# A change to a kernel

A Trainium2 kernel in raw Bass. Each change is traced through the code before it is run; then its result is given, and at the end why.

## The inputs

From the reference program:

~~~python
kernel_name = 'mk_recurrent_d2_jaxref_r8_0a98ec'
~~~

The reference program's inputs, by name, type and shape:

~~~text
L0_attn_x: float32 [4, 512, 256]
L0_attn_wq: float32 [256, 2048]
L0_attn_wk: float32 [256, 512]
L0_attn_wv: float32 [256, 64]
L0_attn_wo: float32 [256, 256]
L0_ffn_w_gate_up: float32 [2048, 256]
L0_ffn_w_proj: float32 [256, 1024]
L1_attn_Wq: float32 [256, 256]
L1_attn_bq: float32 [256]
L1_attn_Wk: float32 [256, 256]
L1_attn_bk: float32 [256]
L1_attn_Wv: float32 [256, 256]
L1_attn_bv: float32 [256]
L1_attn_Wo: float32 [256, 256]
L1_attn_bo: float32 [256]
L1_ffn_W0: float32 [1024, 256]
L1_ffn_bias0: float32 [1024]
L1_ffn_W1: float32 [256, 1024]
L1_ffn_bias1: float32 [256]
~~~

## The kernel

This version passes the check below. Parts that the changes do not touch are left out, as marked.

~~~python
import numpy as np
import concourse.bass as bass
from concourse import mybir
from contextlib import ExitStack
F32 = mybir.dt.float32
F32R = mybir.dt.float32r
BF16 = mybir.dt.bfloat16
F16 = mybir.dt.float16
ALU = mybir.AluOpType
ACT = mybir.ActivationFunctionType
AX = mybir.AxisListType
P = 128
B, SEQ, DIM = 4, 512, 256
TT = SEQ // P
DC = DIM // P
EPS = 1e-5
NH, NKV, DQK, DV = 16, 4, 128, 16
REP = NH // NKV
WIN, FRONT = 64, 32
SCALE0 = 1.0 / float(np.sqrt(np.float32(DQK)))
QT = 32
NT = P // QT
# ... lines 23 to 25 left out
SLOT = 32
DVE1 = DV + 1
HID = 1024
HC = HID // P
GS = 64
EPS_RMS = float(np.finfo(np.float32).eps)
HD = 16
# ... lines 33 to 44 stand in the diff
    def __init__(self, sem, per):
        self.sem, self.per = sem, per
    def at(self, b, count):
        return b * self.per + count
def misc_jobs(b):
    jobs = []
    for s in range(NKV * TT):
# ... lines 52 to 59 stand in the diff
    order = [(0, name) for name in front + [("v0",)]]
    for b in range(B):
        following = [(b + 1, name) for name in front] if b + 1 < B else []
# ... lines 63 to 69 stand in the diff
        if name[0] in PLACED:
            bank[b, name] = PLACED[name[0]][name[-1] % len(PLACED[name[0]])]
# ... lines 72 to 74 left out
    before, last = {}, {}
    for job in order:
# ... lines 77 to 82 stand in the diff
def ffn_at(b, s):
    per_unit = FFN_LATER if b else FFN_FIRST
    n = sum(per_unit[:s])
# ... lines 86 to 91 left out
def build(nc, A, out):
    ctx = ExitStack()
    with ctx:
        def sb(name, shape, dt=F32):
            return ctx.enter_context(nc.sbuf_tensor(name, shape, dt))
        def sem(name):
            return ctx.enter_context(nc.semaphore(name))
        def sig(name, per):
            return Signal(sem(name), per)
# ... lines 101 to 104 left out
        wpT = sb("wpT", [P, HC, DIM])
        w1q_sb = sb("w1q_sb", [P, DC, DIM])
        w1k_sb = sb("w1k_sb", [P, DC, DIM])
        w1v_sb = sb("w1v_sb", [P, DC, DIM])
# ... lines 109 to 115 stand in the diff
        b1_bc = sb("b1_bc", [P, DIM])
        cos_sb = sb("cos_sb", [P, SEQ])
        sin_sb = sb("sin_sb", [P, SEQ])
# ... lines 119 to 124 left out
        X = sb("X", [P, 2, TT, DIM])
        xnT = sb("xnT", [P, DC, SEQ])
        xnT_hi = sb("xnT_hi", [P, DC, SEQ], F32R)
        xnT_lo = sb("xnT_lo", [P, DC, SEQ], F32R)
# ... lines 129 to 132 left out
        H = sb("H", [P, HC, SEQ])
        th = sb("th", [P, 2, SEQ])
        H16 = H[:, :, :].bitcast(F16)
        V0 = sb("V0", [P, TT, NKV * DVE1])
        VW = sb("VW", [P, NWIN, NKV * DVE1])
# ... lines 138 to 147 stand in the diff
        KT_AT, Q_AT, SW_AT, KW_AT, SM_AT, PT_AT = 0, 1024, 5120, 6144, 7680, 8704
# ... lines 149 to 151 left out
        def cut(at, *dims):
            n = int(np.prod(dims))
            names = "abcd"[:len(dims)]
            v = region[:, at:at + n]
            if len(dims) == 1:
                return v
            return v.rearrange(f"p ({' '.join(names)}) -> p {' '.join(names)}",
                               **{c: d for c, d in zip(names, dims)})
# ... lines 160 to 168 left out
        sq = cut(SQ_AT, 2, SEQ)
        F = cut(SQ_AT, TT, DIM)
        TE0 = cut(KT_AT, TT, DIM)
        P1 = cut(0, 8, SEQ)
        Tn = cut(4096, 2, HD, GH * (S16 // 2))
        Y = cut(7680, 2, SEQ)
# ... lines 175 to 182 stand in the diff
        PG = PIECE // GS
        TERN_ORDER = [0, 4, 2, 1, 5, 3]
        x_slot1 = X[:, 1, :, :].rearrange("p t d -> p (t d)")
# ... lines 186 to 193 left out
        small = H[:, HC - 1, :]
        tsum = [small[:, 0 + 40 * i:0 + 40 * i + PG] for i in range(NPIECE)]
        tthr = [small[:, 16 + 40 * i:16 + 40 * i + PG] for i in range(NPIECE)]
        tscl = [small[:, 32 + 40 * i:32 + 40 * i + PG // 2].bitcast(BF16) for i in range(NPIECE)]
# ... lines 198 to 204 stand in the diff
        at = {job: n for n, job in enumerate(order)}
# ... lines 206 to 216 stand in the diff
        L0T = NKV * TT
        t_full = sig("t_full", L0T + L1S)
# ... lines 219 to 226 stand in the diff
        tables_loaded = sem("tables_loaded")
# ... lines 228 to 231 left out
        const_set = sem("const_set")
# ... lines 233 to 238 left out
        xnT_ready = sig("xnT_ready", 2 * DC)
# ... lines 240 to 261 left out
        sg_step = sig("sg_step", 2 * TT)
# ... lines 263 to 277 stand in the diff
        wt_full, wt_freed = sem("wt_full"), sem("wt_freed")
# ... lines 279 to 281 left out
        tern_step = [sem("tern_dve"), sem("tern_pool")]
# ... lines 283 to 289 stand in the diff
                "xt": lambda: [(xlo_ready, n + 1)],
                "xh": lambda: [(xnT_ready, DC + n + 1)],
# ... lines 292 to 294 left out
                "gate": lambda: [(gate_done, n + 1)],
# ... lines 296 to 305 stand in the diff
        def misc(b, name):
            return misc_bank[bank_of[b, name]]
        def misc_take(pe, b, name):
            if before[b, name]:
                b0, earlier = before[b, name]
                for signal, count in released(earlier):
                    pe.wait_ge(signal.sem, signal.at(b0, count))
        def misc_done(ins, name):
            ins.then_inc(misc_full, 1)
        def misc_wait(eng, b, name):
            eng.wait_ge(misc_full, at[b, name] + 1)
# ... lines 317 to 323 left out
        TURN_UNITS = (3, 6)
# ... lines 325 to 332 left out
        def _(sp):
            def load_x(b):
                if b == 1:
                    sp.wait_ge(f_part, 2 * N_F)
                if b >= 2:
                    sp.wait_ge(out_stored[b % 2].sem, out_stored[b % 2].at(b // 2, 0))
                sp.dma_start(X[:, b % 2], A["x"][b].rearrange("(t p) d -> p t d", p=P))\
                    .then_inc(x_loaded[b % 2].sem, 16)
            def load_wrope(b, r):
                if r >= 5:
                    sp.wait_ge(cos_done.sem, cos_done.at(b, r - 4))
                elif b:
# ... lines 345 to 381 stand in the diff
            def load_windows(b):
                sp.wait_ge(v0_stored.sem, v0_stored.at(b, 16))
                for k in range(SPAN // QT):
                    src = v_rows[WIN + k * QT:WIN + k * QT + NWIN * QT].rearrange("(n p) d -> p n d", p=QT)
                    sp.dma_start(VW[k * QT:(k + 1) * QT, :, :], src).then_inc(vw_loaded.sem, 16)
                front = v_rows[0:FRONT].unsqueeze(1).broadcast_to([FRONT, NWIN, NKV * DVE1])
                sp.dma_start(VW[SPAN:P, :, :], front).then_inc(vw_loaded.sem, 16)
            def store(b, t):
                sp.wait_ge(x2_ready.sem, x2_ready.at(b, t + 1))
                sp.dma_start(out[b, t * P:(t + 1) * P, :], X[:, b % 2, t, :])\
                    .then_inc(out_stored[b % 2].sem, 16)
            def load_piece(n):
                i, rows = TERN_ORDER[n], PIECE // DIM
                if n >= 4:
                    sp.wait_ge(tern_act, 3 * (0 if n == 4 else 2) + 1)
# ... lines 397 to 402 left out
            def load_ffn1(n):
                if n == 0:
                    sp.wait_ge(tern_act, 3 * 4 + 1)
                else:
                    sp.wait_ge(f_part, 2 * n)
# ... lines 408 to 422 left out
            for b in range(B):
# ... lines 424 to 439 left out
                if b + 1 < B:
# ... lines 441 to 450 stand in the diff
                store(B - 1, t)
            for k in range(2):
                sp.wait_ge(out_stored[k].sem, out_stored[k].at(B // 2, 0))
        @block.gpsimd
        def _(pool):
            def chunks(ap):
                return ap.rearrange("(c p) n -> p c n", p=P)
            def rotate(b, r):
                g, i = r // 5, r % 5
                dst = rotated(g, i)
# ... lines 461 to 504 left out
            for b in range(B):
# ... lines 506 to 509 left out
                if b == 0:
                    for dst, src in ((w1q_sb, "w1q"), (w1k_sb, "w1k"), (w1v_sb, "w1v")):
                        pool.dma_start(dst[:, :, :], chunks(A[src])).then_inc(w1_loaded, 16)
# ... lines 513 to 529 left out
        def _(act):
            act.dma_start(ident[:, :], A["ident"]).then_inc(ident_loaded, 16)
            for dst, src in ((cos_sb, "cos"), (sin_sb, "sin")):
# ... lines 533 to 539 stand in the diff
            act.dma_start(wo0_sb[:, :, :], A["wo0"].rearrange("(c p) n -> p c n", p=P)).then_inc(w_loaded, 16)
            def prepare(n):
                i = TERN_ORDER[n]
                own = i >= NGU
                act.wait_ge(tern_loaded[i], 16)
                if turn(i):
                    act.wait_ge(tern_ready[own], turn(i))
                nc.scalar.activation(tern_w[own], tern_raw[i], ACT.Copy).then_inc(tern_act, 1)
                act.wait_ge(tern_act, 3 * n + 1)
                nc.scalar.activation(tern_a[own], tern_w[own], ACT.Abs).then_inc(tern_act, 1)
                nc.scalar.activation(tern_s[own], tern_w[own], ACT.Sign).then_inc(tern_act, 1)
            prepare(0)
            prepare(1)
            def turned_weights(k):
# ... lines 554 to 556 left out
                if n < 8:
                    dst = wguT[:, n % 2, (n // 2) * 512:(n // 2) * 512 + 512]
# ... lines 559 to 562 left out
                nc.scalar.activation(dst, src, ACT.Copy).then_inc(wt_freed, 1)
# ... lines 564 to 593 left out
            def key_windows(b, g):
                act.wait_ge(rope_done.sem, rope_done.at(b, 5 * g + 1))
                if g:
                    act.wait_ge(s_full.sem, s_full.at(b, TT * g))
                keys = kT[:, g % 2, :]
                for k in range(SPAN // QT):
                    src = keys[:, WIN + k * QT:WIN + k * QT + NWIN * QT].rearrange("p (n j) -> p n j", j=QT)
                    nc.scalar.activation(kW[:, :, k * QT:(k + 1) * QT], src, ACT.Copy).then_inc(kw_ready.sem, 1)
                front = keys[:, 0:FRONT].unsqueeze(1).broadcast_to([P, NWIN, FRONT])
                nc.scalar.activation(kW[:, :, SPAN:P], front, ACT.Copy).then_inc(kw_ready.sem, 1)
            def exps(b, u):
                for i in range(NT):
                    act.wait_ge(mx0_done.sem, mx0_done.at(b, NT * u + i + 1))
                    nc.scalar.activation(Sm[:, u % 2, i, :], Sm[:, u % 2, i, :], ACT.Exp,
                                         bias=nb0[:, u % 2, i:i + 1], scale=-1.0)\
                        .then_inc(p0_ready.sem, 1)
            def turned_outputs(b, c):
                misc_wait(act, b, ("ot", c))
                nc.scalar.activation(OT0[:, c, :], misc(b, ("ot", c))[:, :], ACT.Copy).then_inc(ot_ready.sem, 1)
            def half_tanh(b, i):
                misc_wait(act, b, ("gate", i))
                if b or i >= 2:
# ... lines 616 to 630 stand in the diff
                    swap(b, r)
            front(0)
            for b in range(B):
                if b == 0:
                    prepare(2)
                    act.wait_ge(w_loaded, 16 * N_W)
                    nc.scalar.activation(bo_bc[:, :], bo_bc[:, :], ACT.Copy, scale=0.5).then_inc(bo_halved, 1)
# ... lines 638 to 659 left out
                for t in range(TT):
                    act.wait_ge(f_ready.sem, f_ready.at(b, t + 1))
                    nc.scalar.activation(TE0[:, t, :], F[:, t, :], ACT.Tanh, scale=0.5)\
# ... lines 663 to 698 stand in the diff
        def _(pe):
            pe.wait_ge(ident_loaded, 16)
            def turn_weights(k):
# ... lines 702 to 709 left out
                dst = misc(*order[turn_job(k)])[:, 0:256].bitcast(BF16)
                for j in range(4):
                    if n < 8:
                        row = (n // 2) * 4 + j
                        src = tern_q[:, row * DIM + (n % 2) * P:row * DIM + (n % 2) * P + P]
                    else:
                        at_ = 2 * HID * DIM // P + (j % 2) * HID + (2 * (n - 8) + j // 2) * P
                        src = tern_q[:, at_:at_ + P]
                    mm = nc.tensor.transpose(dst[:, j * P:(j + 1) * P], src, identb[:, :])
                mm.then_inc(wt_full, 1)
# ... lines 720 to 807 left out
            def token_rows(b, name, lhs, rhs, n):
                misc_take(pe, b, name)
                for c in range(n):
                    mm = nc.tensor.matmul(misc(b, name)[:, 0:DIM], lhs(c), rhs(c),
# ... lines 812 to 818 left out
            pe.wait_ge(tables_loaded, 16 * N_TAB)
            values0(0)
            for b in range(B):
                def ffn_job(kind, i):
                    name, col = (kind, i), (kind == "up") * HID + i * P
                    misc_take(pe, b, name)
                    for n, (part, c) in enumerate((part, c) for part in (xnT_hi, xnT_lo) for c in range(DC)):
                        mm = nc.tensor.matmul(misc(b, name)[:, :], wguT[:, c, col:col + P], part[:, c, :],
                                              start=(n == 0), stop=(n == 2 * DC - 1))
# ... lines 828 to 834 stand in the diff
                    for c in range(HC):
                        mm = nc.tensor.matmul(misc(b, ("proj", t))[:, 0:DIM], H[:, c, t * P:(t + 1) * P],
                                              wpT[:, c, :], start=(c == 0), stop=(c == HC - 1))
                    return mm
                for s in range(NKV * TT + 2):
                    if s == NKV * TT:
                        pe.wait_ge(h_ready.sem, h_ready.at(b, HC))
                        projected(0)
                    if s < NKV * TT:
# ... lines 844 to 848 left out
                        if b == 0 and s in TURN_UNITS:
                            first = 6 * TURN_UNITS.index(s)
                            for k in range(6):
                                turn_weights(first + k)
                            pe.wait_ge(wt_freed, first + 6)
# ... lines 854 to 890 left out
                        mm = nc.tensor.matmul(misc(b, ("qk", j))[:, cols], w[:, c, (j // 2) * P:(j // 2 + 1) * P],
                                              xnT[:, c, cols], start=(c == 0), stop=(c == DC - 1))
                    if h == 1:
                        misc_done(mm, ("qk", j))
                def values1(j):
                    misc_take(pe, b, ("v1", j))
                    for t in range(2):
                        tok = (2 * j + t) * P
                        for c in range(DC):
                            mm = nc.tensor.matmul(misc(b, ("v1", j))[:, t * DIM:(t + 1) * DIM],
# ... lines 901 to 904 left out
                pe.wait_ge(xnT_ready.sem, xnT_ready.at(b, DC + 1))
# ... lines 906 to 909 left out
                pe.wait_ge(xnT_ready.sem, xnT_ready.at(b, DC + 2))
# ... lines 911 to 914 left out
                def up1_job(i):
                    name = ("dup", i)
                    misc_take(pe, b, name)
                    for n, (k, c) in enumerate((k, c) for k in range(3) for c in range(DC)):
                        mm = nc.tensor.matmul(misc(b, name)[:, :], w0T[:, k, c, i * P:(i + 1) * P],
# ... lines 920 to 968 stand in the diff
                        pe.wait_ge(o_step.sem, o_step.at(b, 3 * (NKV + g - 1) + 1))
                    for h in range(GH):
                        n = 4 * GH * g + GH * k + h
                        mm = nc.tensor.matmul(o_bank[h * SLOT:h * SLOT + DVE1, :], V1[:, k, GH * g + h, :],
# ... lines 973 to 1012 stand in the diff
                if b + 1 < B:
                    front(b + 1)
                pe.wait_ge(y_ready.sem, y_ready.at(b, 2))
                for t in range(TT):
                    rows = slice(t * P, (t + 1) * P)
                    token_rows(b, ("wo1", t), lambda c: Y[:, c, rows], lambda c: wo1_sb[:, c, :], 2)
                if b + 1 < B:
# ... lines 1020 to 1029 stand in the diff
            nc.vector.memset(V1[:, :, :, HD:DVE1], 1.0).then_inc(const_set, 1)
            nc.vector.memset(o_bank[:, :], 0.0).then_inc(const_set, 1)
            def scales(i):
                n = TERN_ORDER.index(i)
# ... lines 1034 to 1041 left out
            def quantise(i):
# ... lines 1043 to 1051 left out
                nc.vector.tensor_tensor(q, w, a, ALU.add).then_inc(tern_ready[0], 1)
# ... lines 1053 to 1172 left out
            def gate_of(b, layer, t, f):
                TE = (TE0, TE1)[layer]
                dve.wait_ge(te_ready.sem, te_ready.at(b, layer * TT + t + 1))
                nc.vector.scalar_tensor_tensor(out=TE[:, t, :], in0=TE[:, t, :], scalar=1.0, in1=f,
                                               op0=ALU.add, op1=ALU.mult).then_inc(g_ready.sem, 1)
# ... lines 1178 to 1191 left out
            for b in range(B):
# ... lines 1193 to 1220 left out
                def gated_attention(t):
                    misc_wait(dve, b, ("wo0", t))
# ... lines 1223 to 1239 left out
                def half_rows(h):
                    cols = slice(h * 256, (h + 1) * 256)
                    dve.wait_ge(xnT_ready.sem, xnT_ready.at(b, DC + h + 1))
                    nc.vector.tensor_copy(x16[:, :, cols], xnT[:, :, cols]).then_inc(x16_ready.sem, 1)
                def values1(j):
                    misc_wait(dve, b, ("v1", j))
                    src = misc(b, ("v1", j))[:, :].rearrange("p (t h d) -> p t h d", t=2, d=HD)
                    bias = bv_bc[:, :].rearrange("p (h d) -> p h d", d=HD).unsqueeze(1)\
# ... lines 1248 to 1286 stand in the diff
                                            ALU.add).then_inc(e_ready.sem, 1)
                for m in range(4 * NH):
                    maximum(m)
                    g, i = m // (4 * GH), m % (4 * GH)
                    if i == 15:
# ... lines 1292 to 1308 stand in the diff
                    nc.vector.transpose(Y[:, k, :], Tn[:, k, :, :].rearrange("p d c -> p (d c)"))\
                        .then_inc(y_ready.sem, 1)
                dve.wait_ge(g_ready.sem, g_ready.at(b, 2 * TT))
                def gated_output(t):
                    misc_wait(dve, b, ("wo1", t))
# ... lines 1314 to 1336 left out
    first = ((j <= i) & (j > i - WIN)) | ((j < FRONT) & (j <= i - WIN))
    first = np.tile(first.reshape(NT, 1, QT, P), (1, REP, 1, 1)).reshape(NT, P, P).transpose(1, 0, 2)
# ... lines 1339 to 1346 left out
def kernel(L0_attn_x, L0_attn_wq, L0_attn_wk, L0_attn_wv, L0_attn_wo, L0_ffn_w_gate_up, L0_ffn_w_proj,
# ... lines 1348 to 1352 left out
    def halves(w):
        return np.asarray(w).reshape(DIM, -1, DQK // 2, 2).transpose(1, 0, 3, 2).reshape(-1, DIM, DQK)
    rope_weights = np.concatenate([halves(L0_attn_wk)[:, None],
                                   halves(L0_attn_wq).reshape(NKV, REP, DIM, DQK)], axis=1)
    rope_weights = rope_weights.reshape(5 * NKV, DIM, DQK)
# ... lines 1358 to 1371 stand in the diff
    }
    nc = bacc.Bacc("TRN2", target_bir_lowering=False, num_devices=1)
    arrays, A = {}, {}
    for name, a in data.items():
        a = np.ascontiguousarray(a)
# ... lines 1377 to 1382 left out
~~~

## The check

Each version is built for the chip and then run in the instruction-level simulator with its race detector on. The run must end, and the outputs must be finite and agree with the reference within bounds. A version can fail by a data race, a semaphore race, a deadlock, NaN or inf, wrong values, a read of memory that it has not written, or a refusal by the build. The simulator fills memory that was never written with NaN and refuses most reads of bytes that still belong to an earlier tile.

## Change 1, to the kernel above

~~~diff
--- before.py
+++ after.py
@@ -33,12 +33,14 @@
 GH = 4
 NG = NH // GH
 SCALE1 = 1.0 / float(np.sqrt(HD))
-HALF = 4 * HD
-NPAIR = NH // 2
+ROWS = 2 * HD
 LEAD = 4 * GH + 12
 WIDE_FROM = 4 * NH - LEAD
-N_SPILL, N_DEAL = 6, 8
-UP_FIRST, DOWN_FROM, DOWN_STEP = 6, 3, 9
+QUADS = LEAD // GH
+UP_PER_QUAD = (1, 1, 1, 1, 1, 1, 2)
+MT_QUAD = 5
+DOWN_STEPS = {0: (0, 12), 1: (0, 12), **{q: (1, 4) for q in range(3, 9)}, **{q: (2, 4) for q in range(11, 17)},
+              **{q: (3, 8) for q in range(20, 26, 2)}}
 RSQRT = 13
 S16 = SEQ // 32
 class Signal:
@@ -52,8 +54,8 @@
         jobs += [("rope", r) for r in rope_at(s)] + ffn_at(b, s) + ([("ot", 0)] if s == OT_UNIT else [])
     jobs += [("proj", 0), ("proj", 1), ("ot", 1), ("wo0", 0), ("wo0", 1), ("proj", 2), ("proj", 3), ("wo0", 2), ("wo0", 3)]
     jobs += [("xh", 0), ("v1", 0), ("xh", 1)] + [("qk", j) for j in range(4)] + [("v1", 1)]
-    jobs += [("dup", i) for i in range(HC)] + [("down", 0), ("down", 1), ("mt", 0), ("down", 2), ("down", 3)]
-    jobs += [("mt", g) for g in range(1, NG)]
+    jobs += [("dup", i) for i in range(MT_QUAD + 1)] + [("mt", 0)] + [("dup", i) for i in range(MT_QUAD + 1, HC)]
+    jobs += [("down", 0)] + [(kind, t) for t in range(1, TT) for kind in ("mt", "down")]
     return jobs
 def misc_order():
     front = [("xt", 0, c) for c in range(DC)] + [("rope", r) for r in range(5)]
@@ -63,7 +65,7 @@
         order += [(b, name) for name in misc_jobs(b)] + following + [(b, ("wo1", t)) for t in range(TT)]
         order += [(b + 1, ("v0",))] if b + 1 < B else []
     return order
-PLACED = {"xh": (0,), "qk": (1, 2, 3, 4), "v1": (5, 6), "dup": (1, 2, 3, 4), "down": (3, 4, 1, 2), "mt": (2,)}
+PLACED = {"xh": (0,), "qk": (1, 2, 3, 4), "v1": (5, 6), "dup": (3, 4), "down": (2,), "mt": (2,)}
 def misc_banks(order):
     bank, turn = {}, 0
     for b, name in order:
@@ -77,6 +79,8 @@
         before[job] = last.get(bank[job])
         last[bank[job]] = job
     return bank, before
+TANHS = (7, 21, 37, 54)
+FFN_ROWS, GATES = (33, 47, 62), (38, 53)
 OT_UNIT = NKV * TT - 1
 FFN_FIRST = [0, 0, 0, 2, 0, 1, 1, 2, 0, 1, 1, 2, 2, 2, 2, 0]
 FFN_LATER = [0, 0, 2, 2, 0, 0, 2, 2, 0, 0, 2, 2, 2, 1, 1, 0]
@@ -109,7 +113,8 @@
         wo1_sb = sb("wo1_sb", [P, 2, DIM])
         w0T = sb("w0T", [P, 3, DC, HID], BF16)
         w1T = sb("w1T", [P, 3, HC, DIM], BF16)
-        bqk_sb = sb("bqk_sb", [P, 4])
+        bqk_sb = sb("bqk_sb", [P, 8])
+        own_rows = sb("own_rows", [P, 2])
         b0_sb = sb("b0_sb", [P, HC])
         bv_bc = sb("bv_bc", [P, DIM])
         bo_bc = sb("bo_bc", [P, DIM])
@@ -138,10 +143,8 @@
         V1 = sb("V1", [P, TT, NH, DVE1])
         o_turned = sb("o_turned", [P, SEQ])
         rden = sb("rden", [P, S16])
-        Qp = sb("Qp", [P, NPAIR, SEQ], F32R)
-        Kp = sb("Kp", [P, NPAIR, SEQ], F32R)
-        mones = sb("mones", [P, P], F32R)
-        mrow = (xnT_hi, xnT_lo)
+        Qp = sb("Qp", [P, NG, SEQ])
+        Kp = sb("Kp", [P, NG, SEQ])
         mx1 = sb("mx1", [P, 2, 4 * GH])
         nm1 = sb("nm1", [P, 2, 4 * GH])
         nb0 = sb("nb0", [P, 2, REP])
@@ -175,8 +178,7 @@
         x16 = cut(6144, SEQ).bitcast(F16).rearrange("p (c n) -> p c n", c=DC)
         TE1 = cut(10752, TT, DIM)
         e16 = F.bitcast(F16)
-        mr = cut(6656, 2, P)[0:4 * GH].bitcast(F32R)
-        stage = [cut(at_, 2, 2, SEQ).bitcast(F32R) for at_ in (7680, 0)]
+        mr = cut(6656, P)[0:4 * GH]
         WCOL = 2 * HID * DIM // P + DIM * HID // P
         PIECE = 1024
         NGU, NPIECE = 2 * HID * DIM // P // PIECE, WCOL // PIECE
@@ -198,7 +200,6 @@
         fraw = x_slot1
         N_F = 4
         v_rows = nc.dram_tensor("v_rows", (SEQ, NKV * DVE1), F32, kind="Internal").ap()
-        scratch = nc.dram_tensor("scratch", (2, 2, 2, 3, HD, GH, SEQ), F32, kind="Internal").ap()
         bank = [ctx.enter_context(nc.psum_tensor(f"bank{i}", [P, 512], F32)) for i in range(8)]
         s_bank, t_bank, o_bank, m_bank = bank[0:2], bank[2:4], bank[4], bank[5:8]
         order = misc_order()
@@ -206,11 +207,17 @@
         bank_of, before = misc_banks(order)
         misc_bank = m_bank + t_bank + s_bank
         s_ring, t_ring = s_bank + m_bank[0:1], t_bank + m_bank[1:2]
+        s_quad = s_bank + m_bank[0:2]
+        def scores_bank(m):
+            return s_quad[m % 4] if m < LEAD else s_ring[(m - LEAD) % 3]
+        def scores_tile(m):
+            g, p, par = m // (4 * GH), m % (4 * GH) // 2, m % 2
+            return g, 2 * (1 - p % 2) + par, p // 2
         def turned_bank(n):
             if n < WIDE_FROM:
                 return t_ring[n % 3]
             k = (n - WIDE_FROM) % 6
-            return t_ring[k] if k < 3 else s_ring[(4 * NH - 6 + k) % 3]
+            return (t_ring + s_ring)[k]
         misc_full = sem("misc_full")
         L0S, L1S = NKV * TT, 4 * NH
         s_full = sig("s_full", L0S + L1S)
@@ -219,8 +226,6 @@
         o_full = sig("o_full", NKV + NG)
         x_loaded = [sig(f"x_loaded{k}", 16) for k in range(2)]
         wrope_loaded = [sig(f"wrope_loaded{k}", 16 * NKV) for k in range(5)]
-        spilled = [sig(f"spilled{j}", N_SPILL * 16) for j in range(2)]
-        dealt = [sig(f"dealt{g}", N_DEAL * 16) for g in range(NG)]
         m_loaded = [sig(f"m_loaded{k}", 2 * 64) for k in range(2)]
         out_stored = [sig(f"out_stored{k}", 16 * TT) for k in range(2)]
         ident_loaded = sem("ident_loaded")
@@ -263,15 +268,14 @@
         bias_part = sig("bias_part", TT)
         biased = sig("biased", TT)
         bo_halved = sem("bo_halved")
-        hi_ready = sig("hi_ready", 4)
-        lo_ready = sig("lo_ready", 4)
+        q_ready = sig("q_ready", NG)
+        k_ready = sig("k_ready", NG)
         x16_ready = sig("x16_ready", DC)
         v1_ready = sig("v1_ready", 2)
         gelu_done = sig("gelu_done", HC)
         mx1_done = sig("mx1_done", 4 * NH)
         nm1_ready = sig("nm1_ready", NG)
-        mrhi_ready = sig("mrhi_ready", NG)
-        mrlo_ready = sig("mrlo_ready", NG)
+        mr_ready = sig("mr_ready", NG)
         p1_ready = sig("p1_ready", 4 * NH)
         e_ready = sig("e_ready", TT)
         y_ready = sig("y_ready", 2)
@@ -283,7 +287,7 @@
         tern_ready = [sem("tern_gu"), sem("tern_p")]
         f_part = sem("f_part")
         f_part_act = sem("f_part_act")
-        N_TAB, N_W, N_W1 = 3, 9, 4
+        N_TAB, N_W, N_W1 = 3, 10, 4
         def released(name):
             kind, n = name[0], name[-1]
             return {
@@ -296,10 +300,10 @@
                 "up": lambda: [(h_ready, n + 1)],
                 "proj": lambda: [(f_ready, n + 1)],
                 "wo0": lambda: [(sg_step, n + 1)],
-                "qk": lambda: [(lo_ready, n + 1)],
+                "qk": lambda: [((q_ready, k_ready)[n % 2], 2 * (n // 2) + 2)],
                 "v1": lambda: [(v1_ready, n + 1)],
                 "dup": lambda: [(gelu_done, n + 1)],
-                "mt": lambda: [(mrlo_ready, n + 1)],
+                "mt": lambda: [(mr_ready, n + 1)],
                 "down": lambda: [(e_ready, n + 1)],
                 "wo1": lambda: [(sg_step, TT + n + 1)],
             }[kind]()
@@ -345,37 +349,12 @@
                     sp.wait_ge(cos_done.sem, cos_done.at(b - 1, 5 * NKV + r - 4))
                 sp.dma_start(wrope[:, r % 5], A["wrope"][r].rearrange("(c p) n -> p c n", p=P))\
                     .then_inc(wrope_loaded[r % 5].sem, 16)
-            def spill(b, half):
-                for which in range(2):
-                    j = 2 * half + which
-                    sp.wait_ge(hi_ready.sem, hi_ready.at(b, j + 1))
-                    sp.wait_ge(lo_ready.sem, lo_ready.at(b, j + 1))
-                    for par in range(2):
-                        src = stage[half][par * HALF:(par + 1) * HALF, which].bitcast(F32)
-                        sp.dma_start(scratch[half, which, par, 0:2].rearrange("k d r s -> (d r) k s"), src)                            .then_inc(spilled[half].sem, 16)
-                        if which:
-                            sp.dma_start(scratch[half, 1, par, 2].rearrange("d r s -> (d r) s"), src[:, 0, :])                                .then_inc(spilled[half].sem, 16)
-            def deal(b, g):
-                half, r0 = g // 2, (g % 2) * 2
-                if r0 == 0:
-                    sp.wait_ge(spilled[half].sem, spilled[half].at(b, N_SPILL * 16))
-                for par in range(2):
-                    for dup in range(2):
-                        rows = slice(par * HALF + dup * 2 * HD, par * HALF + (dup + 1) * 2 * HD)
-                        for dst, which, first in ((Qp, 0, 0), (Kp, 1, dup)):
-                            src = scratch[half, which, par, first:first + 2, :, r0:r0 + 2, :]
-                            sp.dma_start(dst[rows, 2 * g:2 * g + 2, :].bitcast(F32),
-                                         src.rearrange("k d r s -> (k d) (r s)")).then_inc(dealt[g].sem, 16)
             def max_rows(b, g):
-                if g >= 2:
-                    sp.wait_ge(t_full.sem, t_full.at(b, L0T + 4 * GH * (g - 1)))
-                for part, done in enumerate((mrhi_ready, mrlo_ready)):
-                    sp.wait_ge(done.sem, done.at(b, g + 1))
-                    for par in range(2):
-                        row = par * HALF + part
-                        sp.dma_start(mrow[g % 2][row:row + 1, :, :].bitcast(F32)
-                                     .rearrange("o h (t c) -> o (h t) c", c=P),
-                                     mr[par * 8:par * 8 + 8, part, :].bitcast(F32)).then_inc(m_loaded[g % 2].sem, 16)
+                sp.wait_ge(mr_ready.sem, mr_ready.at(b, g + 1))
+                for h in range(GH):
+                    row = h * ROWS + HD * (1 - g % 2)
+                    sp.dma_start(Qp[row:row + 1, g, :].rearrange("o (t c) -> o t c", c=P),
+                                 mr[h * TT:(h + 1) * TT, :]).then_inc(m_loaded[g % 2].sem, 16)
             def store_values(b):
                 sp.wait_ge(v0_ready.sem, v0_ready.at(b, 1))
                 sp.dma_start(v_rows.rearrange("(t p) n -> p t n", p=P), V0[:, :, :]).then_inc(v0_stored.sem, 16)
@@ -441,10 +420,6 @@
                     load_x(b + 1)
                     for r in range(5):
                         load_wrope(b + 1, r)
-                for half in range(2):
-                    spill(b, half)
-                    deal(b, 2 * half)
-                    deal(b, 2 * half + 1)
                 for g in range(NG):
                     max_rows(b, g)
             for t in range(TT):
@@ -533,7 +508,7 @@
                 act.dma_start(dst[:, :], A[src]).then_inc(tables_loaded, 16)
             act.dma_start(wv_sb[:, :, :], A["wv"].rearrange("(c p) n -> p c n", p=P)).then_inc(tables_loaded, 16)
             for dst, src in ((mask_first, "mask_first"), (mask_rest, "mask_rest"), (identb, "identb"),
-                             (bqk_sb, "bqk"), (b0_sb, "b0")):
+                             (bqk_sb, "bqk"), (own_rows, "own_rows"), (b0_sb, "b0")):
                 act.dma_start(dst[:, :], A[src]).then_inc(w_loaded, 16)
             for dst, src in ((bv_bc, "bv"), (bo_bc, "bo"), (b1_bc, "b1")):
                 act.dma_start(dst[:, :], A[src].partition_broadcast(P)).then_inc(w_loaded, 16)
@@ -616,15 +591,14 @@
                     act.wait_ge(h_ready.sem, h_ready.at(b, max(i - 1, 0)))
                 nc.scalar.activation(th[:, i % 2, :], misc(b, ("gate", i))[:, :], ACT.Tanh, scale=0.5)\
                     .then_inc(th_ready.sem, 1)
-            def high_part(b, j):
-                misc_wait(act, b, ("qk", j))
-                src = misc(b, ("qk", j))[:, :]
-                dst = stage[j // 2][:, j % 2, 0, :]
-                if j % 2 == 0:
-                    src = src.rearrange("p (q s) -> p q s", s=S16)
-                    dst = dst.rearrange("p (s q) -> p q s", s=S16)
-                nc.scalar.activation(dst, src, ACT.Identity, bias=bqk_sb[:, j:j + 1])\
-                    .then_inc(hi_ready.sem, 1)
+            def queries(b, half):
+                misc_wait(act, b, ("qk", 2 * half))
+                src = misc(b, ("qk", 2 * half))[:, :].rearrange("p (q s) -> p q s", s=S16)
+                for odd in range(2):
+                    g = 2 * half + odd
+                    nc.scalar.activation(Qp[:, g, :].rearrange("p (s q) -> p q s", s=S16), src, ACT.Identity,
+                                         bias=bqk_sb[:, g:g + 1], scale=own_rows[:, odd:odd + 1])\
+                        .then_inc(q_ready.sem, 1)
             def front(b):
                 xnT_copies(b)
                 for r in range(5):
@@ -663,36 +637,33 @@
                         .then_inc(te_ready.sem, 1)
                 for h in range(2):
                     xnT_half(b, h)
-                for j in range(4):
-                    high_part(b, j)
+                for half in range(2):
+                    queries(b, half)
+                def max_rows(g):
+                    misc_wait(act, b, ("mt", g))
+                    nc.scalar.activation(mr[:, :], misc(b, ("mt", g))[0:4 * GH, 0:P], ACT.Copy)\
+                        .then_inc(mr_ready.sem, 1)
                 for i in range(HC):
                     misc_wait(act, b, ("dup", i))
                     nc.scalar.activation(H16[:, i, 0:SEQ], misc(b, ("dup", i))[:, :], ACT.Gelu,
                                          bias=b0_sb[:, i:i + 1]).then_inc(gelu_done.sem, 1)
-                def max_high(g):
-                    misc_wait(act, b, ("mt", g))
-                    nc.scalar.activation(mr[:, 0, :], misc(b, ("mt", g))[0:4 * GH, 0:P], ACT.Copy)\
-                        .then_inc(mrhi_ready.sem, 1)
+                    if i == MT_QUAD:
+                        max_rows(0)
                 def half_tanh1(t):
                     act.wait_ge(e_ready.sem, e_ready.at(b, t + 1))
                     nc.scalar.activation(TE1[:, t, :], e16[:, t, 0:DIM], ACT.Tanh, scale=0.5)\
                         .then_inc(te_ready.sem, 1)
                 nc.scalar.activation(warm[:, :], ones1[:, :], ACT.Exp)
-                half_tanh1(0)
-                max_high(0)
-                for t in range(1, TT - 1):
-                    half_tanh1(t)
-                act.wait_ge(spilled[1].sem, spilled[1].at(b, N_SPILL * 16))
                 for g in range(NG):
                     for i in range(4 * GH):
                         n = 4 * GH * g + i
                         act.wait_ge(t_full.sem, t_full.at(b, L0T + n + 1))
                         nc.scalar.activation(P1[:, n % 8, :], turned_bank(n)[:, :], ACT.Exp, scale=SCALE1)\
                             .then_inc(p1_ready.sem, 1)
-                        if n == 3:
-                            half_tanh1(TT - 1)
                         if i == 5 and g + 1 < NG:
-                            max_high(g + 1)
+                            max_rows(g + 1)
+                        if n in TANHS:
+                            half_tanh1(TANHS.index(n))
                 if b + 1 < B:
                     front(b + 1)
         @block.tensor
@@ -828,7 +799,7 @@
                     misc_done(mm, name)
                 if b == 0:
                     pe.wait_ge(w_loaded, 16 * N_W)
-                    pe.wait_ge(const_set, 7)
+                    pe.wait_ge(const_set, 4)
                 pe.wait_ge(xlo_ready.sem, xlo_ready.at(b, DC))
                 def projected(t):
                     misc_take(pe, b, ("proj", t))
@@ -920,49 +891,41 @@
                                               x16[:, c, :], start=(n == 0), stop=(n == 3 * DC - 1))
                     misc_done(mm, name)
                 def scores1(m):
-                    g, i = m // (4 * GH), m % (4 * GH)
-                    hp, t, par = i // 8, i // 2 % 4, i % 2
-                    if m >= 3:
+                    g, h, t = scores_tile(m)
+                    if m >= LEAD + 3:
                         pe.wait_ge(mx1_done.sem, mx1_done.at(b, m - 2))
-                    elif m == 2:
-                        pe.wait_ge(xnT_ready.sem, xnT_ready.at(b, 2 * DC))
+                    elif m >= 4:
+                        pe.wait_ge(mx1_done.sem, mx1_done.at(b, m - 3))
+                    elif m >= 2:
+                        pe.wait_ge(q_ready.sem, q_ready.at(b, 2))
                     else:
                         pe.wait_ge(v1_ready.sem, v1_ready.at(b, m + 1))
-                    rows = slice(par * HALF, (par + 1) * HALF)
-                    nc.tensor.matmul(s_ring[m % 3][:, :], Qp[rows, 2 * g + hp, t * P:(t + 1) * P],
-                                     Kp[rows, 2 * g + hp, :], start=True, stop=True)\
-                        .then_inc(s_full.sem, 1)
-                def scores_ahead(m):
                     if m % (4 * GH) == 0:
-                        g = m // (4 * GH)
-                        pe.wait_ge(dealt[g].sem, dealt[g].at(b, N_DEAL * 16))
-                    scores1(m)
-                    scores1(m + 1)
+                        pe.wait_ge(q_ready.sem, q_ready.at(b, g + 1))
+                        pe.wait_ge(k_ready.sem, k_ready.at(b, g + 1))
+                    rows = slice(h * ROWS, (h + 1) * ROWS)
+                    nc.tensor.matmul(scores_bank(m)[:, :], Qp[rows, g, t * P:(t + 1) * P], Kp[rows, g, :],
+                                     start=True, stop=True).then_inc(s_full.sem, 1)
                 def turn_max(g):
                     pe.wait_ge(nm1_ready.sem, nm1_ready.at(b, g + 1))
                     misc_take(pe, b, ("mt", g))
                     misc_done(nc.tensor.transpose(misc(b, ("mt", g))[0:4 * GH, 0:P], nm1[:, g % 2, :],
                                                   ident[:, :]), ("mt", g))
-                def scores_turned(g, k, hp):
-                    keys = slice(k * P, (k + 1) * P)
-                    for par in range(2):
-                        n = 4 * GH * g + GH * k + 2 * hp + par
-                        if n >= WIDE_FROM + 6:
-                            pe.wait_ge(p1_ready.sem, p1_ready.at(b, n - 5))
-                        elif n >= WIDE_FROM + 3:
-                            pe.wait_ge(mx1_done.sem, mx1_done.at(b, 4 * NH - 5 + n - WIDE_FROM))
-                        elif n >= 3:
-                            pe.wait_ge(p1_ready.sem, p1_ready.at(b, n - 2))
-                        else:
-                            pe.wait_ge(e_ready.sem, e_ready.at(b, n + 1))
-                        rows = slice(par * HALF, (par + 1) * HALF)
-                        nc.tensor.matmul(turned_bank(n)[:, :], Kp[rows, 2 * g + hp, keys], Qp[rows, 2 * g + hp, :],
-                                         start=True, stop=False)
-                    for par in range(2):
-                        n = 4 * GH * g + GH * k + 2 * hp + par
-                        rows = slice(par * HALF, (par + 1) * HALF)
-                        nc.tensor.matmul(turned_bank(n)[:, :], mones[rows, :], mrow[g % 2][rows, hp, :],
-                                         start=False, stop=True).then_inc(t_full.sem, 1)
+                def scores_turned(n):
+                    g, k, h = n // (4 * GH), n // GH % TT, n % GH
+                    if n >= WIDE_FROM + 6:
+                        pe.wait_ge(p1_ready.sem, p1_ready.at(b, n - 5))
+                    elif n >= WIDE_FROM + 3:
+                        pe.wait_ge(mx1_done.sem, mx1_done.at(b, 4 * NH - 5 + n - WIDE_FROM))
+                    elif n >= 3:
+                        pe.wait_ge(p1_ready.sem, p1_ready.at(b, n - 2))
+                    elif n == 2:
+                        pe.wait_ge(mx1_done.sem, mx1_done.at(b, LEAD))
+                    else:
+                        pe.wait_ge(gelu_done.sem, gelu_done.at(b, HC - 1 + n))
+                    rows = slice(h * ROWS, (h + 1) * ROWS)
+                    nc.tensor.matmul(turned_bank(n)[:, :], Kp[rows, g, k * P:(k + 1) * P], Qp[rows, g, :],
+                                     start=True, stop=True).then_inc(t_full.sem, 1)
                 def attend1(g, k):
                     pe.wait_ge(p1_ready.sem, p1_ready.at(b, 4 * GH * g + GH * (k + 1)))
                     if k == 0:
@@ -973,40 +936,51 @@
                                               P1[:, n % 8, :], start=(k == 0), stop=(k == TT - 1))
                     if k == TT - 1:
                         mm.then_inc(o_full.sem, 1)
-                def down(first, last):
-                    for m in range(first, min(last, TT * 3 * HC)):
-                        t, n = m // (3 * HC), m % (3 * HC)
-                        name = ("down", t)
-                        if n == 0:
-                            misc_take(pe, b, name)
+                def down(t, first, last):
+                    name = ("down", t)
+                    if first == 0:
+                        misc_take(pe, b, name)
+                    for n in range(first, last):
                         mm = nc.tensor.matmul(misc(b, name)[:, 0:DIM], H16[:, n % HC, t * P:(t + 1) * P],
                                               w1T[:, n // HC, n % HC, :],
                                               start=(n == 0), stop=(n == 3 * HC - 1))
-                        if n == 3 * HC - 1:
-                            misc_done(mm, name)
-                for i in range(UP_FIRST):
-                    up1_job(i)
-                for m in range(0, LEAD, 2):
-                    if m == 4 * GH + 2:
+                    if last == 3 * HC:
+                        misc_done(mm, name)
+                ups = iter(range(HC))
+                for quad in range(QUADS):
+                    for h in range(GH):
+                        scores1(GH * quad + h)
+                    for _ in range(UP_PER_QUAD[quad]):
+                        up1_job(next(ups))
+                    if quad == MT_QUAD:
                         turn_max(0)
-                    scores_ahead(m)
-                    if UP_FIRST + m // 2 < HC:
-                        up1_job(UP_FIRST + m // 2)
-                    if m // 2 == DOWN_FROM:
-                        pe.wait_ge(gelu_done.sem, gelu_done.at(b, HC))
-                    n = DOWN_STEP * (m // 2 - DOWN_FROM)
-                    down(max(n, 0), n + DOWN_STEP)
-                pe.wait_ge(v1_ready.sem, v1_ready.at(b, 2))
+                def down_part(q):
+                    if q in DOWN_STEPS:
+                        t, count = DOWN_STEPS[q]
+                        first = sum(c for p, (j, c) in DOWN_STEPS.items() if j == t and p < q)
+                        if q == 0:
+                            pe.wait_ge(gelu_done.sem, gelu_done.at(b, HC))
+                        down(t, first, first + count)
                 for g in range(NG):
                     pe.wait_ge(m_loaded[g % 2].sem, m_loaded[g % 2].at(b, 64 * (g // 2) + 64))
                     for k in range(TT):
-                        for hp in range(2):
-                            n = 4 * GH * g + GH * k + 2 * hp
-                            scores_turned(g, k, hp)
-                            if n + LEAD < 4 * NH:
-                                scores_ahead(n + LEAD)
-                            if (k, hp) == (1, 0) and g + 1 < NG:
+                        n = 4 * GH * g + GH * k
+                        q = n // 2
+                        if n >= WIDE_FROM:
+                            for h in range(GH):
+                                scores_turned(n + h)
+                            if k == 1 and g + 1 < NG:
                                 turn_max(g + 1)
+                            down_part(q)
+                        else:
+                            for hp in range(2):
+                                for m in (n + 2 * hp, n + 2 * hp + 1):
+                                    scores_turned(m)
+                                for m in (n + 2 * hp, n + 2 * hp + 1):
+                                    scores1(m + LEAD)
+                                if (k, hp) == (1, 0):
+                                    turn_max(g + 1)
+                                down_part(q + hp)
                         if k or g:
                             attend1(g if k else g - 1, (k - 1) % TT)
                 attend1(NG - 1, TT - 1)
@@ -1020,10 +994,6 @@
                     values0(b + 1)
         @block.vector
         def _(dve):
-            nc.vector.memset(mones[:, :].bitcast(F32), 0.0).then_inc(const_set, 1)
-            dve.wait_ge(const_set, 1)
-            for par in range(2):
-                nc.vector.memset(mones[par * HALF:par * HALF + 2, :].bitcast(F32), 1.0).then_inc(const_set, 1)
             nc.vector.memset(ones1[:, :], 1.0).then_inc(const_set, 1)
             nc.vector.memset(V0[:, :, :].rearrange("p t (g d) -> p t g d", d=DVE1)[:, :, :, DV:DVE1], 1.0)\
                 .then_inc(const_set, 1)
@@ -1248,39 +1218,29 @@
                         .broadcast_to([P, 2, NH, HD])
                     nc.vector.tensor_tensor(V1[:, 2 * j:2 * j + 2, :, 0:HD], src, bias, ALU.add)\
                         .then_inc(v1_ready.sem, 1)
-                def low_part(j):
-                    misc_wait(dve, b, ("qk", j))
-                    dve.wait_ge(hi_ready.sem, hi_ready.at(b, j + 1))
-                    src, (hi, lo) = misc(b, ("qk", j))[:, :], (stage[j // 2][:, j % 2, part, :] for part in range(2))
-                    if j % 2 == 0:
-                        src = src.rearrange("p (q s) -> p q s", s=S16)
-                        hi = hi.rearrange("p (s q) -> p q s", s=S16)
-                        lo = lo.rearrange("p (s q) -> p q s", s=S16)
-                    nc.vector.scalar_tensor_tensor(out=lo, in0=src, scalar=bqk_sb[:, j:j + 1], in1=hi,
-                                                   op0=ALU.add, op1=ALU.subtract)\
-                        .then_inc(lo_ready.sem, 1)
+                def keys(half):
+                    misc_wait(dve, b, ("qk", 2 * half + 1))
+                    for odd in range(2):
+                        g = 2 * half + odd
+                        nc.vector.tensor_scalar(Kp[:, g, :], misc(b, ("qk", 2 * half + 1))[:, :],
+                                                own_rows[:, odd:odd + 1], bqk_sb[:, NG + g:NG + g + 1],
+                                                ALU.mult, ALU.add).then_inc(k_ready.sem, 1)
                 half_rows(0)
                 values1(0)
                 half_rows(1)
-                for j in range(4):
-                    low_part(j)
+                for half in range(2):
+                    keys(half)
                 values1(1)
-                FFN_ROWS, GATES = (12, 17, 22, 27), (16, 21, 26, 35)
                 def maximum(m):
-                    g, i = m // (4 * GH), m % (4 * GH)
-                    column = i % 2 * 8 + i // 2
+                    g, h, t = scores_tile(m)
+                    column = h * TT + t
                     dve.wait_ge(s_full.sem, s_full.at(b, L0S + m + 1))
-                    nc.vector.tensor_reduce(mx1[:, g % 2, column:column + 1], s_ring[m % 3][:, :], AX.X, ALU.max)\
+                    nc.vector.tensor_reduce(mx1[:, g % 2, column:column + 1], scores_bank(m)[:, :], AX.X, ALU.max)\
                         .then_inc(mx1_done.sem, 1)
                 def negate_max(g):
                     dve.wait_ge(mx1_done.sem, mx1_done.at(b, 4 * GH * (g + 1)))
                     nc.vector.tensor_scalar(nm1[:, g % 2, :], mx1[:, g % 2, :], -1.0, None, ALU.mult)\
                         .then_inc(nm1_ready.sem, 1)
-                def max_low(g):
-                    misc_wait(dve, b, ("mt", g))
-                    dve.wait_ge(mrhi_ready.sem, mrhi_ready.at(b, g + 1))
-                    nc.vector.tensor_tensor(mr[:, 1, :], misc(b, ("mt", g))[0:4 * GH, 0:P], mr[:, 0, :],
-                                            ALU.subtract).then_inc(mrlo_ready.sem, 1)
                 def ffn_rows(t):
                     misc_wait(dve, b, ("down", t))
                     nc.vector.tensor_tensor(e16[:, t, 0:DIM], misc(b, ("down", t))[:, 0:DIM], b1_bc[:, :],
@@ -1292,17 +1252,17 @@
                         negate_max(g)
                     if i == 15 and g >= 2:
                         outputs1(b, g - 2)
-                    if i == 2 and g:
-                        max_low(g - 1)
                     if m in FFN_ROWS:
                         ffn_rows(FFN_ROWS.index(m))
                     if m in GATES:
                         t = GATES.index(m)
                         gate_of(b, 1, t, e16[:, t, 0:DIM])
-                max_low(NG - 1)
+                gate_of(b, 1, 2, e16[:, 2, 0:DIM])
                 if b + 1 < B:
                     first_norm(b + 1)
+                ffn_rows(3)
                 outputs1(b, NG - 2)
+                gate_of(b, 1, 3, e16[:, 3, 0:DIM])
                 outputs1(b, NG - 1)
                 dve.wait_ge(o_step.sem, o_step.at(b, 3 * (NKV + NG)))
                 for k in range(2):
@@ -1358,14 +1318,20 @@
     wo1 = np.asarray(L1_attn_Wo).reshape(2, S16 // 2, NG, GH, DIM).transpose(0, 3, 2, 1, 4)
     def dealt(v):
         v = np.asarray(v)
-        return np.moveaxis(v.reshape(*v.shape[:-1], 2, GH, 2, HD), -3, -1).reshape(v.shape)
-    bq, bk = (dealt(v).reshape(2, P) for v in (L1_attn_bq, L1_attn_bk))
+        return np.swapaxes(v.reshape(*v.shape[:-1], 2, 2, GH, HD), -3, -2).reshape(v.shape)
+    def placed(v, row):
+        rows = np.full((2, 2, GH, 2, HD), 0, np.float32)
+        for odd in range(2):
+            rows[:, odd, :, odd] = dealt(v).reshape(2, GH, 2, HD)[:, :, odd]
+            rows[:, odd, :, 1 - odd, 0] = row
+        return rows.reshape(NG, P)
+    own = np.stack([np.arange(P) // HD % 2 == odd for odd in range(2)], axis=1).astype(np.float32)
     data = {
         "x": L0_attn_x, "wrope": rope_weights, "wv": L0_attn_wv,
         "wo0": L0_attn_wo, "wgu": L0_ffn_w_gate_up, "wp": L0_ffn_w_proj,
         "w1q": dealt(L1_attn_Wq), "w1k": dealt(L1_attn_Wk), "w1v": L1_attn_Wv, "wo1": wo1.reshape(DIM, DIM),
         "w0T": np.asarray(L1_ffn_W0).T, "w1T": np.asarray(L1_ffn_W1).T,
-        "bqk": np.stack([bq[0], bk[0], bq[1], bk[1]], axis=1),
+        "bqk": np.concatenate([placed(L1_attn_bq, 0), placed(L1_attn_bk, 1)]).T, "own_rows": own,
         "b0": np.asarray(L1_ffn_bias0).reshape(HC, P).T,
         "bv": L1_attn_bv, "bo": L1_attn_bo, "b1": L1_ffn_bias1,
         "identb": np.eye(P, dtype=ml_dtypes.bfloat16), **constants(),
~~~

### Trace

1. The hunks, in order.
 - Constants: `ROWS`=32, `QUADS`=LEAD//GH=7, `UP_PER_QUAD`, `DOWN_STEPS`, `TANHS`, `FFN_ROWS`, `GATES`.
 - Job order and `PLACED`: `dup` moves to indices (3,4), `down` to 2, where `mt` already is.
 - `bqk_sb` is [128,8]; `own_rows` is [128,2]; `Qp`, `Kp` are fp32 [128,4,512]; `mr` is one buffer; `stage`, `scratch`, `mones` go.
 - `scores_bank`, `scores_tile` and `turned_bank` change. Semaphores `q_ready`, `k_ready`, `mr_ready` replace the hi/lo, spill and deal ones.
 - SP loses spill and deal. ACT gets `queries` and `max_rows`. PE gets a new schedule. DVE gets `keys` and later ffn rows and gates.
 - Host: `dealt`, `placed`, `own`.

2. Host layout. `dealt` turns (half, odd, h, d) into (half, h, odd, d), so head 4(2·half+odd)+h sits at rows 32h+16·odd. `placed` fills `rows[:, odd, :, odd]` with a (2,4,16) bias and sets `rows[:, odd, :, 1 - odd, 0]` to 0 for Q and 1 for K. `.T` of the concatenated [8,128] gives [128,8]. Group g uses bqk columns g and 4+g. The numbers agree.

3. Operands. `queries` computes Identity(own·x+bias) from PSUM with [P,1] pointers; the Trainium skill states that ScalarE applies per-partition scale and bias. `keys` uses two fp32 pointer scalars, one dtype as required. Non-own rows become 0, except the K marker row, 1. The first maxima therefore see a zero Q row and are plain q·k. SBUF use for Qp/Kp falls from 32 KiB to 16 KiB per partition. Matmul rows start at 0, 32, 64, 96, which are legal row tiles.

4. Are rows and maxima matched? `scores_tile(0)` is (g0,h2,t0), m=2 gives h0,t0, and m=15 gives h1,t3; all 16 pairs occur once per group. The maximum goes to column 4h+t. `mr[h*TT:(h+1)*TT]` is copied to row 32h+16(1-g%2) as (t c). That is the marker row, and `Kp` holds 1 there, so the turned product carries −max. Each group makes four DMAs, 64 increments; group 2 waits for 128. `m_loaded` agrees with `sig(..., 2 * 64)`.

5. Loads and constants. ACT makes 6+3+1=10 loads for `N_W`=10. Three memsets go, so 7 becomes 4: ones1, V0, V1, o_bank. Other waits on `const_set`, if any, are left out.

6. Score banks. `s_quad` is banks 0,1,5,6; `s_ring` is 0,1,5. m=0,1 wait for `v1_ready` 1,2. m=2 takes bank 5 from xh(1): `q_ready` 2 comes after ACT's `xnT_half` work. m=3 takes bank 6 from qk(0), released by that same count. m=4..30 wait for count m−3; m=28 reuses bank 0 of m=24, needing 25, which is m−3. m=31 reuses m=28 and waits for 29. The banks are free.

7. Turned banks 2,3,6. n=0 takes bank 2 after dup(6): `gelu_done` 7. n=1 waits for 8. n=2 takes bank 6 last used by m=27 and waits for `mx1_done` 28. n=39 takes bank 0, whose last score is m=61, and waits for 62; n=41 waits for 64 and m=63 is in bank 5. n=42 waits for `p1_ready` 37, covering n=36. This closes.

8. Does issue order match misc order? Ups: 1×6+2=8. At quad 5 six dups are out, then mt0, then dup6 and dup7. down0 runs at q=0,1 (24 matmuls), mt1 at n=4, down1 at q=3..8 (24), mt2 at n=20, down2 at q=11..16 (24), mt3 in the wide branch at n=36, down3 at q=20,22,24 (24), reached by n=40,44,48. That is the list's order, so `misc_full` counts stay true.

9. Is there a cycle? Bank 7 alternates mt and down.
 - mt1 needs `e_ready` 1, made after maximum 33; `scores1(33)` is issued just before `turn_max(1)`. down1 at n=6 needs `mr_ready` 2, made by ACT after n=5, already issued.
 - mt2 after n=20,21 needs `e_ready` 2 from m=47. Score 47 was issued at n=18, down1 ended at n=16, and `outputs1(0)` needs attend(0,3), issued before n=20.
 - mt3 needs maximum 63 and ffn row 2 at m=62; down2 ended before `scores1(62)`. `outputs1(1)` follows `negate_max(3)`.
 - Gates 38 and 53 need tanhs at n=7 and 21; their scores are issued at n=10 and 24.
No cycle.

10. The tail. DVE does gate 2 (tanh at n=37, after mt3), `first_norm`, `ffn_rows(3)` (down3 ends at n=48), `outputs1(2)`, gate 3. attend(3,0) at n=52..55 waits for `outputs1(2)`, which needs attend(2,3), issued at n=48..51. Tanh 3 at n=54 needs `e_ready` 4, and its score is issued before attend(3,0). The tail closes.

11. Can `mr` be overwritten during its DMA? `max_rows(g+1)` runs after `t_full` of n=16g+5, and that matmul followed PE's `m_loaded` wait for g. Closed. `nm1[0]` is rewritten at m=47; DVE waited for down0 at m=33, whose count lies after mt0. `nm1[1]` at m=63 is behind down1 likewise.

12. Qp and Kp in the next batch: ACT has waited for all `t_full` of b. DVE's `keys` waits for a qk job issued after them, and the Trainium skill says matmuls complete in program order. The marker-row DMA writes only after that group's 16 maxima. The removed `spilled` wait guarded `stage`, which no longer exists.

13. Gate 3 now reads `e16`, an alias of `F` and `sq`, after `first_norm(b + 1)`. Could the next batch write `sq` before that read? The writer of `sq` and the body of `first_norm` are left out. The printed lines show no such write, and ACT's `front(b + 1)` starts only after n=63. This stays the weakest place.

14. Forecast: banks, counts, layout and waits all close. The riskiest new access is the DMA of −max into `Qp`, closed by `mr_ready` before it and `m_loaded` after it. The residual risk is a race on the `sq` alias in unseen lines. A pass is expected.

Verdict before the run: it passes the check (chance of passing: 80 in 100).

### Result

The version passed the check. It also gave the right result on a Trainium2 chip.

## Why change 1 passed

A near version failed with a data race:

~~~text
PsumBankConflict: PSUM bank conflict (core 0): PE WRITE(bank1) and the earlier DVE READ(bank1) both use PSUM bank 1, partitions 0-31, and nothing orders them: the earlier instruction is DVE instruction #431 and engine PE is only synchronized with DVE instructions through #430.
Prior Instruction I-8077 : DVE TensorReduce wait:S[s_full]>=79 out=[dt.float32@mx1_set+19:[[32, 128], [1, 1]]] in=[dt.float32@bank1_set:[[512, 128], [1, 512]]] op=AluOpType.max axis=AxisListType.X  update:S[mx1_done]++1
[cut]
~~~

From that version to this one:

~~~diff
--- before.py
+++ after.py
@@ -218,5 +218,5 @@
                 return t_ring[n % 3]
             k = (n - WIDE_FROM) % 6
-            return t_ring[k] if k < 3 else s_ring[(4 * NH - 6 + k) % 3]
+            return (t_ring + s_ring)[k]
         misc_full = sem("misc_full")
         L0S, L1S = NKV * TT, 4 * NH
~~~

The easiest place to break is the handover of a score bank to the turned scores. `LEAD` is 28, so `scores_bank` now uses `s_ring[(m - LEAD) % 3]`: the last scores m=61, 62, 63 use banks 0, 1, 5. `WIDE_FROM` is 36, and turned tiles n=39, 40, 41 wait for `mx1_done` 62, 63, 64. `return (t_ring + s_ring)[k]` gives them banks 0, 1, 5, so each wait covers the last reader of its own bank.

The near version kept `s_ring[(4 * NH - 6 + k) % 3]`. For k=3 that is 61 % 3 = 1, bank 1, while the wait still counts only to 62. Bank 1's reader is maximum m=62, count 63. The message names it: `s_full` >= 79 is 16+62+1, and `mx1_set+19` is the group 3 half plus column 3 (h=0, t=3). PE was synchronized one DVE instruction short. The PE write is likely n=39 of batch 0; the message does not print it.

The old formula was right with the old `s_ring[m % 3]`, where m=61 lay in bank 1. The deciding rule, from the message and the PSUM page, is that two engines' accesses to one bank and partition quadrant must be ordered. The counts come from the code.

The trace in hindsight. The forecast was right. Step 7 decided it: bank 0 for n=39, last score m=61, wait 62, which is exactly what the near version broke. Step 6 supplied the matching score banks, including the switch at m=28 and m=31. Step 13 rested on left-out lines, the writer of `sq` and the body of `first_norm`; the pass settles that doubt for the checker, and the correct chip run shows no harm there. Step 5 left other `const_set` waits open; the run ended with the right result, so none of them blocked it. The cycle checks in steps 9 and 10 agree with a run that ended.

To carry over. When a change re-phases a PSUM bank rotation, recompute for every later user of those banks which tile last read that bank, and check that the existing count waits reach that reader.
